# Finer-grained start-up of the pairwise interaction kernel: first x load split over two queues, first unit's sides and first pair handed over separately

A Trainium2 kernel in raw Bass, reviewed for correctness before it was run.

## The reference

~~~python
import numpy as np
import jax
import jax.numpy as jnp
def _softmax(x, axis=-1):
    return jax.nn.softmax(x, axis=axis)
def _gelu(x):
    return jax.nn.gelu(x, approximate=True)
def _silu(x):
    return jax.nn.silu(x)
def _sigmoid(x):
    return jax.nn.sigmoid(x)
def _layernorm(x, axis=-1, eps=1e-05):
    m = jnp.mean(x, axis=axis, keepdims=True)
    v = jnp.var(x, axis=axis, keepdims=True)
    return (x - m) / jnp.sqrt(v + eps)
def _scatter_add(tgt, idx, src, axis=0):
    return tgt.at[idx].add(src)
def _segment_sum(src, seg, n):
    return jax.ops.segment_sum(src, seg, n)
kernel_name = 'mk_rec_standalone_d1_rec_r8_76b491'
def setup_inputs(seed: int=0):
    np.random.seed(seed)
    _w = jnp.asarray
    def _rec_inputs():
        import jax
        import jax.numpy as jnp
        _rk = jax.random.key(seed)
        r_x = -9.80646e-05 + 1.00041 * jax.random.normal(jax.random.fold_in(_rk, 1), (512, 256), jnp.float32)
        return r_x
    r_x = _rec_inputs()
    def _L0_rec_setup():
        import jax, jax.numpy as jnp
        import numpy as np
        N_FEATURES = 256
        K_DIM = 16
        BATCH = 256
        key = jax.random.key(seed)
        k1, k2, k3 = jax.random.split(key, 3)
        x = jax.random.normal(k1, (BATCH, N_FEATURES), dtype=jnp.float32)
        w = jax.random.normal(k2, (N_FEATURES,), dtype=jnp.float32)
        v = jax.random.normal(k3, (N_FEATURES, K_DIM), dtype=jnp.float32)
        return {'x': x, 'w': w, 'v': v}
    _L0_rec_all = _L0_rec_setup()
    _L0_rec_in = {k: v for k, v in _L0_rec_all.items() if k in ('w', 'v')}
    del _L0_rec_all
    return {'r_x': r_x, 'L0_rec_w': _L0_rec_in['w'], 'L0_rec_v': _L0_rec_in['v']}
def reference(r_x, L0_rec_w, L0_rec_v):
    import jax
    import jax.numpy as jnp
    def _L0_rec_ref(x, w, v):
        import jax, jax.numpy as jnp
        import numpy as np
        N_FEATURES = 256
        K_DIM = 16
        BATCH = 256
        linear = w * x
        vv = v @ v.T
        inter = jnp.einsum('bi,bj,ij->bij', x, x, vv)
        B = x.shape[0]
        return jnp.concatenate([linear, inter.reshape(B, -1)], axis=1)
    y = _L0_rec_ref(r_x, L0_rec_w, L0_rec_v)
    return y
_drawn_inputs = setup_inputs
def setup_inputs(seed=0):
    import zlib
    import numpy as np
    out = dict(_drawn_inputs(seed))
    spreads = {}
    factors = {'L0_rec_w': 3.971}
    for name, (base, spread) in spreads.items():
        noise = np.random.default_rng([zlib.crc32(name.encode()), seed]).standard_normal(out[name].shape)
        drawn = base * np.exp(spread * noise) if base else spread * noise
        out[name] = jnp.asarray(drawn.astype(out[name].dtype))
    for name, factor in factors.items():
        out[name] = (out[name] * factor).astype(out[name].dtype)
    return out
~~~

## The kernel before

This version passed the check below.

~~~python
import concourse.bass as bass
from concourse import mybir
from contextlib import ExitStack
def pairwise_interactions(nc: bass.Bass, x: bass.AP, w: bass.AP, v: bass.AP, out: bass.AP):
    fp32 = mybir.dt.float32
    bf16 = mybir.dt.bfloat16
    ALU = mybir.AluOpType
    ACT = mybir.ActivationFunctionType
    P = 128
    B, F = x.shape
    K = v.shape[1]
    H = F // P
    PARTS = 3
    TERMS = PARTS * PARTS
    QUAD = 32
    STEP = P // QUAD
    UNIT = 2 * STEP
    ROUND = 32
    ROUNDS = B // ROUND
    STEPS = ROUND // STEP
    UNITS = ROUND // UNIT
    PAIRS = UNIT // 2
    LOT = 3
    LOTS = (ROUNDS - 1) // LOT
    SLOTS = 4
    DMA = 16
    linear_out = out[:, 0:F]
    inter_out = out[:, F:F + F * F]
    ctx = ExitStack()
    with ctx:
        def sb(name, shape, dt=fp32):
            return ctx.enter_context(nc.sbuf_tensor(name, shape, dt))
        def sem(name):
            return ctx.enter_context(nc.semaphore(name))
        x_sb = sb("x_sb", [PARTS * ROUND, ROUNDS * F])
        parts = sb("parts", [PARTS * ROUND, ROUNDS * F], bf16)
        rest0 = sb("rest0", [2 * ROUND, F])
        rest = sb("rest", [2 * ROUND, LOT * F])
        w_sb = sb("w_sb", [ROUND, F])
        linear = sb("linear", [ROUND, ROUNDS * F])
        ident = sb("ident", [P, P])
        pick_left = sb("pick_left", [PARTS * ROUND, ROUND, QUAD], bf16)
        pick_right = sb("pick_right", [PARTS * ROUND, ROUND, QUAD], bf16)
        v_sb = sb("v_sb", [P, H, K])
        vT = sb("vT", [K, F])
        vv = sb("vv", [P, H * F])
        sides = sb("sides", [P, UNITS, 2, 2, F], bf16)
        inter = sb("inter", [P, STEPS, STEP, H * F])
        slot = [ctx.enter_context(nc.psum_tensor(f"slot{n}", [P, 2, 2 * F], fp32)) for n in range(SLOTS)]
        def sides_slot(u):
            return slot[5 * u % SLOTS]
        def pair_slot(u, k):
            return slot[(5 * u + 1 + k) % SLOTS]
        v_loaded = sem("v_loaded")
        w_loaded = sem("w_loaded")
        x_first_loaded = sem("x_first_loaded")
        x_rest_loaded = sem("x_rest_loaded")
        zeroed = sem("zeroed")
        ident_ready = sem("ident_ready")
        picks_ready = sem("picks_ready")
        vT_turned = sem("vT_turned")
        vT_ready = sem("vT_ready")
        vv_done = sem("vv_done")
        vv_ready = sem("vv_ready")
        split0 = sem("split0")
        split = sem("split")
        parts0_ready = sem("parts0_ready")
        parts_ready = sem("parts_ready")
        sides_laid = sem("sides_laid")
        sides_ready = sem("sides_ready")
        pair_made = sem("pair_made")
        pair_scaled = sem("pair_scaled")
        step_stored = [sem(f"step_stored{s}") for s in range(STEPS)]
        linear_made = sem("linear_made")
        linear_stored = sem("linear_stored")
        block = ctx.enter_context(nc.Block())
        @block.sync
        def _(sp):
            for a in range(PARTS):
                sp.dma_start(x_sb[a * ROUND:(a + 1) * ROUND, 0:F], x[0:ROUND, :]).then_inc(x_first_loaded, DMA)
            for a in range(PARTS):
                sp.dma_start(x_sb[a * ROUND:(a + 1) * ROUND, F:].rearrange("p (r f) -> p r f", f=F),
                             x[ROUND:B, :].rearrange("(r p) f -> p r f", p=ROUND)).then_inc(x_rest_loaded, DMA)
            with sp.Fori(0, ROUNDS) as r:
                for s in range(STEPS):
                    sp.wait_ge(pair_scaled, r * (2 * STEPS) + (2 * s + 2))
                    sp.dma_start(inter_out[bass.ds(r * ROUND + s * STEP, STEP), :]
                                 .rearrange("b (p f) -> p b f", p=P),
                                 inter[:, s, :, :]).then_inc(step_stored[s], DMA)
            for s in range(STEPS):
                sp.wait_ge(step_stored[s], DMA * ROUNDS)
        @block.gpsimd
        def _(pool):
            pool.memset(ident[:, :], 0.0).then_inc(zeroed, 1)
            pool.memset(pick_left[:, :, :], 0.0).then_inc(zeroed, 1)
            pool.memset(pick_right[:, :, :], 0.0).then_inc(zeroed, 1)
            pool.wait_ge(zeroed, 1)
            pool.affine_select(out=ident[:, :], in_=ident[:, :], compare_op=ALU.not_equal, fill=1.0,
                               base=0, pattern=[[-1, P]], channel_multiplier=1).then_inc(ident_ready, 1)
            pool.wait_ge(zeroed, 3)
            for pick, pattern in ((pick_left, [[-1, ROUND], [-ROUND, PARTS], [0, PARTS]]),
                                  (pick_right, [[-1, ROUND], [0, PARTS], [-ROUND, PARTS]])):
                columns = pick[:, :, 0:TERMS].rearrange("p e (a c) -> p e a c", c=PARTS)
                pool.affine_select(out=columns, in_=columns, compare_op=ALU.not_equal, fill=1.0,
                                   base=0, pattern=pattern, channel_multiplier=1).then_inc(picks_ready, 1)
            pool.wait_ge(w_loaded, DMA)
            pool.wait_ge(x_first_loaded, PARTS * DMA)
            pool.tensor_tensor(linear[:, 0:F], x_sb[0:ROUND, 0:F], w_sb[:, :], ALU.mult).then_inc(linear_made, 1)
            pool.wait_ge(x_rest_loaded, PARTS * DMA)
            for n in range(LOTS):
                now = slice((1 + n * LOT) * F, (1 + (n + 1) * LOT) * F)
                done = 4 * n
                pool.tensor_copy(parts[:, now], x_sb[:, now]).then_inc(split, 1)
                pool.wait_ge(split, done + 1)
                pool.tensor_tensor(rest[:, :], x_sb[0:2 * ROUND, now], parts[0:2 * ROUND, now],
                                   ALU.subtract).then_inc(split, 1)
                pool.wait_ge(split, done + 2)
                pool.tensor_copy(parts[0:2 * ROUND, now], rest[:, :]).then_inc(split, 1)
                pool.wait_ge(split, done + 3)
                pool.tensor_tensor(rest[0:ROUND, :], rest[0:ROUND, :], parts[0:ROUND, now],
                                   ALU.subtract).then_inc(split, 1)
                pool.wait_ge(split, done + 4)
                pool.tensor_copy(parts[0:ROUND, now], rest[0:ROUND, :]).then_inc(parts_ready, LOT)
                pool.tensor_tensor(linear[:, now].rearrange("p (r f) -> p r f", f=F),
                                   x_sb[0:ROUND, now].rearrange("p (r f) -> p r f", f=F),
                                   w_sb[:, :].rearrange("p (a f) -> p a f", a=1).to_broadcast([ROUND, LOT, F]),
                                   ALU.mult).then_inc(linear_made, 1)
            pool.wait_ge(linear_made, 1 + LOTS)
            pool.dma_start(linear_out.rearrange("(r p) f -> p r f", p=ROUND),
                           linear[:, :].rearrange("p (r f) -> p r f", f=F)).then_inc(linear_stored, DMA)
            pool.wait_ge(linear_stored, DMA)
        @block.tensor
        def _(pe):
            def lay_sides(r, u, to):
                for s in range(2):
                    e = (2 * u + s) * STEP
                    for side, pick in enumerate((pick_left, pick_right)):
                        mm = pe.matmul(to[:, s, side * F:(side + 1) * F],
                                       pick[:, e:e + STEP, :].rearrange("p e k -> p (e k)"),
                                       parts[:, bass.ds(r * F, F)], start=True, stop=True)
                mm.then_inc(sides_laid, 1)
            def make_pairs(r, u, first, last):
                for s in range(2):
                    for k in (2 * s, 2 * s + 1):
                        if k == PAIRS - 1:
                            if not last:
                                pe.wait_ge(sides_ready, r * UNITS + (u + 2))
                        elif not first:
                            pe.wait_ge(pair_scaled, (r * UNITS + u) * PAIRS + (k - 2))
                    for t in range(H):
                        for g in range(STEP):
                            rows = sides[g * QUAD:g * QUAD + TERMS, u, s, :, :]
                            mm = pe.matmul(pair_slot(u, 2 * s + g // 2)[:, g % 2, t * F:(t + 1) * F],
                                           rows[:, 0, t::H], rows[:, 1, :], start=True, stop=True)
                            if t == H - 1 and g % 2 == 1:
                                mm.then_inc(pair_made, 1)
            def round_(r, first, last):
                for u in range(UNITS):
                    unit0, unit_last = first and u == 0, last and u == UNITS - 1
                    if not unit_last:
                        if not unit0:
                            pe.wait_ge(pair_scaled, (r * UNITS + u) * PAIRS - 3)
                        if u < UNITS - 1:
                            lay_sides(r, u + 1, sides_slot(u))
                        else:
                            pe.wait_ge(parts_ready, r + 1)
                            lay_sides(r + 1, 0, sides_slot(u))
                    pe.wait_ge(sides_ready, r * UNITS + (u + 1))
                    make_pairs(r, u, unit0, unit_last)
            pe.wait_ge(v_loaded, DMA)
            pe.wait_ge(ident_ready, 1)
            for h in range(H):
                tr = pe.transpose(slot[0][0:K, 0, h * P:(h + 1) * P], v_sb[:, h, :], ident[:, :])
            tr.then_inc(vT_turned, 1)
            pe.wait_ge(vT_ready, 1)
            for t in range(H):
                mm = pe.matmul(slot[1][:, 0, t * F:(t + 1) * F], vT[:, t::H], vT[:, :], start=True, stop=True)
            mm.then_inc(vv_done, 1)
            pe.wait_ge(picks_ready, 2)
            pe.wait_ge(parts0_ready, 1)
            lay_sides(0, 0, slot[3])
            pe.wait_ge(vv_ready, 1)
            round_(0, True, False)
            with pe.Fori(1, ROUNDS - 1) as r:
                round_(r, False, False)
            round_(ROUNDS - 1, False, True)
        @block.scalar
        def _(act):
            act.dma_start(v_sb[:, :, :], v.rearrange("(h p) k -> p h k", p=P)).then_inc(v_loaded, DMA)
            act.dma_start(w_sb[:, :], w.rearrange("(a f) -> a f", a=1).to_broadcast([ROUND, F])).then_inc(w_loaded, DMA)
            act.wait_ge(vT_turned, 1)
            act.activation(vT[:, :], slot[0][0:K, 0, 0:F], ACT.Copy).then_inc(vT_ready, 1)
            act.wait_ge(vv_done, 1)
            act.activation(vv[:, :], slot[1][:, 0, :], ACT.Copy).then_inc(vv_ready, 1)
            def copy_sides(u, frm):
                act.activation(sides[:, u, :, :, :].rearrange("p s a f -> p s (a f)"), frm[:, :, :],
                               ACT.Copy).then_inc(sides_ready, 1)
            def round_(r, first):
                for u in range(UNITS):
                    act.wait_ge(sides_laid, r * UNITS + (u + 1))
                    if not first:
                        act.wait_ge(pair_made, (r * UNITS + (u + 1 - UNITS)) * PAIRS)
                    if first and u == 0:
                        copy_sides(u, slot[3])
                    else:
                        copy_sides(u, sides_slot((u - 1) % UNITS))
            round_(0, True)
            with act.Fori(1, ROUNDS) as r:
                round_(r, False)
        @block.vector
        def _(dve):
            dve.wait_ge(x_first_loaded, PARTS * DMA)
            dve.tensor_copy(parts[:, 0:F], x_sb[:, 0:F]).then_inc(split0, 1)
            dve.wait_ge(split0, 1)
            dve.tensor_tensor(rest0[:, :], x_sb[0:2 * ROUND, 0:F], parts[0:2 * ROUND, 0:F],
                              ALU.subtract).then_inc(split0, 1)
            dve.wait_ge(split0, 2)
            dve.tensor_copy(parts[0:2 * ROUND, 0:F], rest0[:, :]).then_inc(split0, 1)
            dve.wait_ge(split0, 3)
            dve.tensor_tensor(rest0[0:ROUND, :], rest0[0:ROUND, :], parts[0:ROUND, 0:F],
                              ALU.subtract).then_inc(split0, 1)
            dve.wait_ge(split0, 4)
            dve.tensor_copy(parts[0:ROUND, 0:F], rest0[0:ROUND, :]).then_inc(parts0_ready, 1)
            dve.wait_ge(vv_ready, 1)
            vv_twice = vv[:, :].rearrange("p (a f) -> p a f", a=1).to_broadcast([P, 2, H * F])
            def round_(r, first):
                for s in range(STEPS):
                    for k in range(2):
                        dve.wait_ge(pair_made, r * (2 * STEPS) + (2 * s + k + 1))
                        if not first and k == 0:
                            dve.wait_ge(step_stored[s], r * DMA)
                        dve.tensor_tensor(inter[:, s, 2 * k:2 * k + 2, :],
                                          pair_slot(s // 2, 2 * (s % 2) + k)[:, :, :], vv_twice,
                                          ALU.mult).then_inc(pair_scaled, 1)
            round_(0, True)
            with dve.Fori(1, ROUNDS) as r:
                round_(r, False)
_INS = ['r_x', 'L0_rec_w', 'L0_rec_v']
def kernel(**inputs):
    import numpy as _np
    import concourse.bacc as _bacc
    from concourse import mybir as _mybir
    from concourse.bass_utils import run_bass_kernel_spmd as _run
    nc = _bacc.Bacc("TRN2", target_bir_lowering=False, num_devices=1)
    arrays, args = {}, []
    for name in _INS:
        a = _np.ascontiguousarray(inputs[name])
        arrays[f"in_{name}_dram"] = a
        args.append(nc.dram_tensor(f"in_{name}_dram", a.shape, _mybir.dt.from_np(a.dtype), kind="ExternalInput").ap())
    b, f = inputs['r_x'].shape
    args.append(nc.dram_tensor("out_0_dram", (b, f + f * f), _mybir.dt.float32, kind="ExternalOutput").ap())
    pairwise_interactions(nc, *args)
    r = _run(nc, [arrays], core_ids=[0])
    return r.results[0]["out_0_dram"]
~~~

## The change

The change shortens the time from launch to the first output store. The third copy of the first 32 rows of `x` now loads from the ScalarE queue. The first unit's sides pass to ScalarE one step at a time under `sides0_laid` and `sides0_ready`, and its four pairs are signalled one by one, so VectorE starts after two batch rows' products. The first pair is stored alone under `first_pair_stored`. The steady-state units keep their schedule, with the sides counters starting at the second unit.

~~~diff
--- before.py
+++ after.py
@@ -65,29 +65,45 @@
         split0 = sem("split0")
         split = sem("split")
         parts0_ready = sem("parts0_ready")
         parts_ready = sem("parts_ready")
+        sides0_laid = sem("sides0_laid")
+        sides0_ready = sem("sides0_ready")
         sides_laid = sem("sides_laid")
         sides_ready = sem("sides_ready")
         pair_made = sem("pair_made")
         pair_scaled = sem("pair_scaled")
         step_stored = [sem(f"step_stored{s}") for s in range(STEPS)]
+        first_pair_stored = sem("first_pair_stored")
         linear_made = sem("linear_made")
         linear_stored = sem("linear_stored")
+        def load_x_first(engine, a):
+            engine.dma_start(x_sb[a * ROUND:(a + 1) * ROUND, 0:F], x[0:ROUND, :]).then_inc(x_first_loaded, DMA)
         block = ctx.enter_context(nc.Block())
         @block.sync
         def _(sp):
-            for a in range(PARTS):
-                sp.dma_start(x_sb[a * ROUND:(a + 1) * ROUND, 0:F], x[0:ROUND, :]).then_inc(x_first_loaded, DMA)
+            load_x_first(sp, 0)
+            load_x_first(sp, 1)
             for a in range(PARTS):
                 sp.dma_start(x_sb[a * ROUND:(a + 1) * ROUND, F:].rearrange("p (r f) -> p r f", f=F),
                              x[ROUND:B, :].rearrange("(r p) f -> p r f", p=ROUND)).then_inc(x_rest_loaded, DMA)
-            with sp.Fori(0, ROUNDS) as r:
+            sp.wait_ge(pair_scaled, 1)
+            sp.dma_start(inter_out[0:2, :].rearrange("b (p f) -> p b f", p=P),
+                         inter[:, 0, 0:2, :]).then_inc(first_pair_stored, DMA)
+            sp.wait_ge(pair_scaled, 2)
+            sp.dma_start(inter_out[2:STEP, :].rearrange("b (p f) -> p b f", p=P),
+                         inter[:, 0, 2:STEP, :]).then_inc(step_stored[0], DMA)
+            def store_step(r, s):
+                sp.wait_ge(pair_scaled, r * (2 * STEPS) + (2 * s + 2))
+                sp.dma_start(inter_out[bass.ds(r * ROUND + s * STEP, STEP), :]
+                             .rearrange("b (p f) -> p b f", p=P),
+                             inter[:, s, :, :]).then_inc(step_stored[s], DMA)
+            for s in range(1, STEPS):
+                store_step(0, s)
+            with sp.Fori(1, ROUNDS) as r:
                 for s in range(STEPS):
-                    sp.wait_ge(pair_scaled, r * (2 * STEPS) + (2 * s + 2))
-                    sp.dma_start(inter_out[bass.ds(r * ROUND + s * STEP, STEP), :]
-                                 .rearrange("b (p f) -> p b f", p=P),
-                                 inter[:, s, :, :]).then_inc(step_stored[s], DMA)
+                    store_step(r, s)
+            sp.wait_ge(first_pair_stored, DMA)
             for s in range(STEPS):
                 sp.wait_ge(step_stored[s], DMA * ROUNDS)
         @block.gpsimd
         def _(pool):
@@ -130,44 +146,46 @@
                            linear[:, :].rearrange("p (r f) -> p r f", f=F)).then_inc(linear_stored, DMA)
             pool.wait_ge(linear_stored, DMA)
         @block.tensor
         def _(pe):
-            def lay_sides(r, u, to):
-                for s in range(2):
-                    e = (2 * u + s) * STEP
-                    for side, pick in enumerate((pick_left, pick_right)):
-                        mm = pe.matmul(to[:, s, side * F:(side + 1) * F],
-                                       pick[:, e:e + STEP, :].rearrange("p e k -> p (e k)"),
-                                       parts[:, bass.ds(r * F, F)], start=True, stop=True)
-                mm.then_inc(sides_laid, 1)
-            def make_pairs(r, u, first, last):
+            def lay_step(r, u, s, to):
+                e = (2 * u + s) * STEP
+                for side, pick in enumerate((pick_left, pick_right)):
+                    mm = pe.matmul(to[:, s, side * F:(side + 1) * F],
+                                   pick[:, e:e + STEP, :].rearrange("p e k -> p (e k)"),
+                                   parts[:, bass.ds(r * F, F)], start=True, stop=True)
+                return mm
+            def lay_unit(r, u, to):
+                lay_step(r, u, 0, to)
+                lay_step(r, u, 1, to).then_inc(sides_laid, 1)
+            def multiply(u, s, g, t):
+                rows = sides[g * QUAD:g * QUAD + TERMS, u, s, :, :]
+                return pe.matmul(pair_slot(u, 2 * s + g // 2)[:, g % 2, t * F:(t + 1) * F],
+                                 rows[:, 0, t::H], rows[:, 1, :], start=True, stop=True)
+            def make_unit(r, u, last):
                 for s in range(2):
                     for k in (2 * s, 2 * s + 1):
-                        if k == PAIRS - 1:
-                            if not last:
-                                pe.wait_ge(sides_ready, r * UNITS + (u + 2))
-                        elif not first:
+                        if k < PAIRS - 1:
                             pe.wait_ge(pair_scaled, (r * UNITS + u) * PAIRS + (k - 2))
+                        elif not last:
+                            pe.wait_ge(sides_ready, r * UNITS + (u + 1))
                     for t in range(H):
                         for g in range(STEP):
-                            rows = sides[g * QUAD:g * QUAD + TERMS, u, s, :, :]
-                            mm = pe.matmul(pair_slot(u, 2 * s + g // 2)[:, g % 2, t * F:(t + 1) * F],
-                                           rows[:, 0, t::H], rows[:, 1, :], start=True, stop=True)
+                            mm = multiply(u, s, g, t)
                             if t == H - 1 and g % 2 == 1:
                                 mm.then_inc(pair_made, 1)
-            def round_(r, first, last):
-                for u in range(UNITS):
-                    unit0, unit_last = first and u == 0, last and u == UNITS - 1
+            def units(r, us, last=False):
+                for u in us:
+                    unit_last = last and u == UNITS - 1
                     if not unit_last:
-                        if not unit0:
-                            pe.wait_ge(pair_scaled, (r * UNITS + u) * PAIRS - 3)
+                        pe.wait_ge(pair_scaled, (r * UNITS + u) * PAIRS - 3)
                         if u < UNITS - 1:
-                            lay_sides(r, u + 1, sides_slot(u))
+                            lay_unit(r, u + 1, sides_slot(u))
                         else:
                             pe.wait_ge(parts_ready, r + 1)
-                            lay_sides(r + 1, 0, sides_slot(u))
-                    pe.wait_ge(sides_ready, r * UNITS + (u + 1))
-                    make_pairs(r, u, unit0, unit_last)
+                            lay_unit(r + 1, 0, sides_slot(u))
+                    pe.wait_ge(sides_ready, r * UNITS + u)
+                    make_unit(r, u, unit_last)
             pe.wait_ge(v_loaded, DMA)
             pe.wait_ge(ident_ready, 1)
             for h in range(H):
                 tr = pe.transpose(slot[0][0:K, 0, h * P:(h + 1) * P], v_sb[:, h, :], ident[:, :])
@@ -177,37 +195,51 @@
                 mm = pe.matmul(slot[1][:, 0, t * F:(t + 1) * F], vT[:, t::H], vT[:, :], start=True, stop=True)
             mm.then_inc(vv_done, 1)
             pe.wait_ge(picks_ready, 2)
             pe.wait_ge(parts0_ready, 1)
-            lay_sides(0, 0, slot[3])
-            pe.wait_ge(vv_ready, 1)
-            round_(0, True, False)
+            for s in range(2):
+                lay_step(0, 0, s, slot[3]).then_inc(sides0_laid, 1)
+            for s in range(2):
+                pe.wait_ge(sides0_ready, s + 1)
+                for k in range(2):
+                    if s == 0 and k == 0:
+                        pe.wait_ge(vv_ready, 1)
+                    if s == 1 and k == 1:
+                        pe.wait_ge(sides_ready, 1)
+                    for t in range(H):
+                        for g in (2 * k, 2 * k + 1):
+                            mm = multiply(0, s, g, t)
+                    mm.then_inc(pair_made, 1)
+                if s == 0:
+                    lay_unit(0, 1, sides_slot(0))
+            units(0, range(1, UNITS))
             with pe.Fori(1, ROUNDS - 1) as r:
-                round_(r, False, False)
-            round_(ROUNDS - 1, False, True)
+                units(r, range(UNITS))
+            units(ROUNDS - 1, range(UNITS), last=True)
         @block.scalar
         def _(act):
             act.dma_start(v_sb[:, :, :], v.rearrange("(h p) k -> p h k", p=P)).then_inc(v_loaded, DMA)
+            load_x_first(act, 2)
             act.dma_start(w_sb[:, :], w.rearrange("(a f) -> a f", a=1).to_broadcast([ROUND, F])).then_inc(w_loaded, DMA)
             act.wait_ge(vT_turned, 1)
             act.activation(vT[:, :], slot[0][0:K, 0, 0:F], ACT.Copy).then_inc(vT_ready, 1)
             act.wait_ge(vv_done, 1)
             act.activation(vv[:, :], slot[1][:, 0, :], ACT.Copy).then_inc(vv_ready, 1)
-            def copy_sides(u, frm):
-                act.activation(sides[:, u, :, :, :].rearrange("p s a f -> p s (a f)"), frm[:, :, :],
-                               ACT.Copy).then_inc(sides_ready, 1)
-            def round_(r, first):
+            for s in range(2):
+                act.wait_ge(sides0_laid, s + 1)
+                act.activation(sides[:, 0, s, :, :].rearrange("p a f -> p (a f)"), slot[3][:, s, :],
+                               ACT.Copy).then_inc(sides0_ready, 1)
+            def copy_unit(r, u, first):
+                act.wait_ge(sides_laid, r * UNITS + u)
+                if not first:
+                    act.wait_ge(pair_made, (r * UNITS + (u + 1 - UNITS)) * PAIRS)
+                act.activation(sides[:, u, :, :, :].rearrange("p s a f -> p s (a f)"),
+                               sides_slot((u - 1) % UNITS)[:, :, :], ACT.Copy).then_inc(sides_ready, 1)
+            for u in range(1, UNITS):
+                copy_unit(0, u, True)
+            with act.Fori(1, ROUNDS) as r:
                 for u in range(UNITS):
-                    act.wait_ge(sides_laid, r * UNITS + (u + 1))
-                    if not first:
-                        act.wait_ge(pair_made, (r * UNITS + (u + 1 - UNITS)) * PAIRS)
-                    if first and u == 0:
-                        copy_sides(u, slot[3])
-                    else:
-                        copy_sides(u, sides_slot((u - 1) % UNITS))
-            round_(0, True)
-            with act.Fori(1, ROUNDS) as r:
-                round_(r, False)
+                    copy_unit(r, u, False)
         @block.vector
         def _(dve):
             dve.wait_ge(x_first_loaded, PARTS * DMA)
             dve.tensor_copy(parts[:, 0:F], x_sb[:, 0:F]).then_inc(split0, 1)
@@ -232,8 +264,9 @@
                         dve.tensor_tensor(inter[:, s, 2 * k:2 * k + 2, :],
                                           pair_slot(s // 2, 2 * (s % 2) + k)[:, :, :], vv_twice,
                                           ALU.mult).then_inc(pair_scaled, 1)
             round_(0, True)
+            dve.wait_ge(first_pair_stored, DMA)
             with dve.Fori(1, ROUNDS) as r:
                 round_(r, False)
 _INS = ['r_x', 'L0_rec_w', 'L0_rec_v']
 def kernel(**inputs):
~~~

## The check

The check is the build for the chip, then a run in the instruction-level simulator with its race detector on. The run must end, and the outputs must be finite and agree with the reference within bounds. The ways it can end:

A. it passes
B. a data race: two accesses to the same memory (SBUF, PSUM or DRAM) that nothing orders, a PSUM bank conflict among them
C. a semaphore race: a wait that different increments can meet, or an increment or clear that is not ordered with a wait and can change what the wait sees
D. deadlock or hang: instructions wait on each other for ever, whether the build finds the cycle, the simulator stops, or the run times out
E. NaN or inf turns up in an output or on the way
F. wrong values: finite, but they differ from the reference by more than the check allows
G. a read of memory that was never written or still holds another tile's data, or an access out of bounds
H. the build refuses the kernel: no space, an operand or instruction that the hardware rules do not allow, or a check of the builder such as low-precision accumulation
I. the chip stops the program with an error

## The review, before the run

Constants: ROUNDS=16, UNITS=4, PAIRS=4, STEPS=8, STEP=4. Write U = 4r+u for a global unit. Each PSUM slot is two whole banks, and four slots fill the eight. Sides for unit U+1 go to slot U%4, and pair k of unit U goes to slot (U+1+k)%4.

**Prologue PSUM (most rewritten).**
- The two `lay_step(0, 0, s, slot[3])` calls write bank s of slot 3. ScalarE reads that bank after `sides0_laid >= s+1`. PE filling bank 1 while ScalarE reads bank 0 is two different banks.
- Pair 0 goes to slot 1, which ScalarE read for `vv`; `pe.wait_ge(vv_ready, 1)` precedes it. Pair 1 goes to the unused slot 2.
- `lay_unit(0, 1, sides_slot(0))` overwrites slot 0, read earlier for `vT`. PE passed `vT_ready >= 1` before the `vv` matmuls.
- Pair 2 goes to slot 3 after `sides0_ready >= 2`, so both halves have been copied out. Pair 3 goes to slot 0 after `sides_ready >= 1`, so unit 1's sides have been copied out.
- Each bank still takes matmuls from one row group g for both t. Every matmul uses `start=True` and none accumulates, so the halves of a bank do not disturb each other.

**Renumbered counters.** Unit (0,0) no longer counts in `sides_laid` or `sides_ready`, so unit U is their increment number U.
- PE waits `r * UNITS + u` for its own unit and `r * UNITS + (u + 1)` before pair 3 overwrites the next unit's sides. ScalarE waits `sides_laid >= r * UNITS + u`. All agree, and both totals are 63.
- The prologue increments `pair_made` four times, as a whole unit should. Every multiple of PAIRS in ScalarE's reuse wait therefore holds: round 1, unit 0 waits for 4, exactly unit 0's last read of `sides[:, 0]`.

**Steady-state PSUM reuse.**
- Laying into slot U needs pair 0 of unit U-1 scaled: 4(U-1)+1 = 4U-3, as coded.
- Pair k<3 reuses the slot of pair k+1 of unit U-1: 4(U-1)+k+2 = 4U+k-2, as coded. For U=1 these are 1, then 2, 3, 4.
- Dropping the `first` test is safe because unit 0 no longer goes through `make_unit`. The last unit needs no pair 3 wait, since its earlier wait for 4U-2 covers 4U-3.

**`inter` and the stores.**
- Two DMAs now store step 0 of round 0. Rows 0:2 leave after `pair_scaled >= 1` on `first_pair_stored`; rows 2:4 leave after 2 on `step_stored[0]`.
- VectorE rewrites step 0 only after `dve.wait_ge(first_pair_stored, DMA)` and `step_stored[0] >= 16`, so both halves are covered.
- `step_stored[0]` still gets one increment of 16 per round, reaching 256. Steps 1..7 get theirs from the round 0 loop plus 15 trips. SP waits for `first_pair_stored` before ending.
- The views are [128, 2, 512] on both sides, and the output rows are disjoint. `bass.ds` with a plain integer start already occurred in the passing version.

**Split x load (least trusted).** `x_first_loaded` is now incremented by DMAs from SP and ScalarE, which finish in either order. The only wait value is `PARTS * DMA` = 48, which needs all three. An intermediate wait would be ambiguous, but neither VectorE nor GpSimd has one. The partition ranges 0:32, 32:64 and 64:96 are disjoint.

**Deadlock.** ScalarE does `vT`, `vv`, two half copies, then unit 1. PE does `vv`, both lays, pairs 0 and 1, lay of unit 1, then pairs 2 and 3. No wait points forward. The first store needs only pair 0, so VectorE's wait after round 0 can be met. The final round skips only its last lay, and `parts_ready` still reaches 15.

**Reads and numerics.** Both side matmuls fill 512 columns on all 128 partitions before ScalarE reads, and the half-unit copy has matching [128, 512] shapes. The three-part bf16 split and the fp32 multiply by `vv` are untouched.

Chances: A 92%, B 2%, C 2%, D 1%, E 0.5%, F 0.5%, G 0.5%, H 1%, I 0.5%.

Forecast: A

## The result

The version passed the check.

## Which parts matter

Each of these was run through the same check:

- the change without its part at lines 84 to 89 (from `with sp.Fori(0, ROUNDS) as r:`) of the kernel before: deadlocked ("DeadlockException: Deadlock detected! / simulate(): machine quiescent with 13 timeline(s) still parked — deadlock: /   core 0 I-415: parked on DeviceAcquire { device: Engine { engine: PE, component: WAIT_STAGE }, role: OTHER, parts: DeviceParts { mask: 65535, mode: 0 } }")
- the change without its part at lines 134 to 186 (from `def lay_sides(r, u, to):`) of the kernel before: deadlocked ("DeadlockException: Deadlock detected! / simulate(): machine quiescent with 57 timeline(s) still parked — deadlock: /   core 0 I-283: parked on DeviceAcquire { device: Engine { engine: PE, component: WAIT_STAGE }, role: OTHER, parts: DeviceParts { mask: 65535, mode: 0 } }")
- the change without its part at lines 195 to 236 (from `def copy_sides(u, frm):`) of the kernel before: deadlocked ("DeadlockException: Deadlock detected! / simulate(): machine quiescent with 21 timeline(s) still parked — deadlock: /   core 0 I-278: parked on SemWait { wait: SyncWait { sync_type: semaphore, id: 116, ant_name: Some("sides0_ready"), wait_mode: sem_ge_imm, wait_value: Some(1), wait_reg: None }, receive_overhead_ns: 12 }")

## Why

The start-up path has its own semaphores, and the old counters `sides_laid` and `sides_ready` were renumbered on both ends.

**Sides of unit 0.** PE lays step `s` into bank `s` of `slot[3]` and signals `sides0_laid`. ScalarE waits `act.wait_ge(sides0_laid, s + 1)` before reading that bank, so PE filling bank 1 while ScalarE reads bank 0 touches two different banks. Pair 2 of unit 0 overwrites `slot[3]` only after `pe.wait_ge(sides0_ready, s + 1)` with `s` = 1, when both copies are done. Waiting for only 1 there would let PE write bank 1 while ScalarE may still read it (not run).

**Slot 0.** Unit 1's sides go there, then pair 3 of unit 0. The line `pe.wait_ge(sides_ready, 1)` puts ScalarE's copy between the two.

**Renumbering.** Number the units U = 4r+u. Unit 0 no longer counts, so unit U is increment U of `sides_laid` and `sides_ready`, 63 in all. Keeping the old `u + 2` in the pair 3 wait would ask for `sides_ready` 3 at unit 1. PE has by then laid only units 1 and 2, and unit 3's lay comes later in PE's own code, so it would hang (not run). `pair_made` still gets four increments from unit 0, so the waits on it needed no change.

**First store.** Step 0 of round 0 leaves in two DMAs. `step_stored[0]` counts one of them and `first_pair_stored` the other, and VectorE has a wait for each before it writes step 0 again. The Trainium skill's page "DMA: Bandwidth & Descriptors" says completion is not FIFO per issuing engine. Had both DMAs incremented `step_stored[0]`, a wait for 16 could be met by either, or by a mix of the two (not run).

**First load.** Three DMAs from two queues share `x_first_loaded`. Its only wait value, `PARTS * DMA`, is the full total.

**What the partial runs show.** All three deadlock because one end of a new semaphore is missing.
- Without the part at lines 84 to 89, nothing increments `first_pair_stored`. VectorE stops after `round_(0, True)` with `pair_scaled` at 16. PE, at unit 5, needs 17 before it lays unit 6. The message names PE's wait stage; the semaphore is read from the code.
- Without the part at lines 134 to 186, nothing increments `sides0_laid`. ScalarE stops there after `vv_ready`. The old PE program lays units 0 and 1, then waits for `sides_ready` 1, which only a later ScalarE instruction gives. This too is read from the code.
- Without the part at lines 195 to 236, the message names `sides0_ready` with wait value 1, which is PE's wait before its first product. The old ScalarE code waits first for `sides_laid` 1. In PE's code that increment comes from `lay_unit(0, 1, sides_slot(0))`, after the parked wait. In any case nothing increments `sides0_ready`.

**What is not settled.** These runs show that the parts belong together. They do not probe any wait value. By line count, the third part also holds VectorE's `first_pair_stored` wait, but that run stops before round 1, so the wait's need as a guard for `inter` was not shown. No run isolates the split load, and none measures the time saved.

## On a chip

The time saved stays open, since the check reports none. For the split load, the Trainium skill's page "DMA: Bandwidth & Descriptors" says DMAs from different issuing engines share the same 16 DMA engines, so a second queue saves only issue time. Nothing shown is a run on a chip.

## The review in hindsight

The forecast was right. The deciding step was the renumbering: "unit U is their increment number U", followed by matching PE's two waits and ScalarE's wait to it and by a total of 63 on both counters. Pairing the two half stores with VectorE's two waits closed the other serious risk.

The place it trusted least, the split load, was closed by the single wait value 48; no run isolates that part.

One step was thinner than the rest. "No wait points forward" is asserted after listing the engines' start-up order, without walking each new wait to its increment in code order. The counts elsewhere in the review support it, and the partial runs show that these hand-overs are where a missing end stops the machine.

## What to carry to other kernels

When a first iteration is peeled off and given its own semaphores, change the producer, the consumer and the remaining counters together; each of the three runs with one part left out deadlocked. Recount the increments of every old semaphore that the peeled work no longer feeds, and move its waits by the same amount. When one store becomes two, let the waits before the buffer is rewritten cover both DMAs, for example with a wait for each or one wait for the full total, because DMAs from one queue need not finish in order.
